# A change to a kernel

A Trainium2 kernel in raw Bass. Each change is traced through the code before it is run; then its result is given, and at the end why.

## The inputs

The reference program's inputs, by name, type and shape:

~~~text
x: float32 [4, 256, 256]
itok_BxS_13_99985: int32 [4, 256]
ctx_2048: float32 [4, 256, 256]
mask_BxS2_bk0: bool [4, 256]
L0_attn_q_w: float32 [256, 256]
L0_attn_q_b: float32 [256]
L0_attn_k_w: float32 [256, 256]
L0_attn_k_b: float32 [256]
L0_attn_v_w: float32 [256, 256]
L0_attn_v_b: float32 [256]
L0_attn_o_w: float32 [256, 256]
L0_attn_o_b: float32 [256]
L0_ffn_Wg: float32 [8, 256, 256]
L0_ffn_Wu: float32 [8, 256, 256]
L0_ffn_Wd: float32 [8, 256, 256]
L0_ffn_Wr: float32 [256, 8]
L0_ffn_temperature: float32 [1]
L1_attn_Wq: float32 [256, 256]
L1_attn_bq: float32 [256]
L1_attn_Wk: float32 [256, 256]
L1_attn_bk: float32 [256]
L1_attn_Wv: float32 [256, 256]
L1_attn_bv: float32 [256]
L1_ffn_gate_weight: float32 [8, 256]
L1_ffn_gate_up_weights: float32 [8, 352, 256]
L1_ffn_down_weights: float32 [8, 256, 176]
L1_ffn_shared_gate_up: float32 [704, 256]
L1_ffn_shared_down: float32 [256, 352]
~~~

## The kernel

This version passes the check below. Parts that the changes do not touch are left out, as marked.

~~~python
from contextlib import ExitStack
import numpy as np
import concourse.bass as bass
from concourse import mybir
F32 = mybir.dt.float32
F32R = mybir.dt.float32r
I32 = mybir.dt.int32
U32 = mybir.dt.uint32
U8 = mybir.dt.uint8
ALU = mybir.AluOpType
ACT = mybir.ActivationFunctionType
AXX = mybir.AxisListType.X
P = 128
# ... lines 14 to 23 left out
E0, EX, E1, F1 = 8, 4, 8, 176
FS = 2 * F1
CH_S = -(-FS // P)
CH_R = E1 * F1 // P
N1 = CH_R + CH_S
# ... lines 29 to 38 left out
CONST_W = P + BLK + GS + 8 + QH
U_F0, U_F1 = 2 * EX, 2 * EX + 2 * E0
S_F0, S_F1 = 2 * U_F0, 2 * U_F1
S_END = S_F1 + 2 * N1
W_X0, W_F0, W_X1 = KC * D, 3 * KC * D, 2 * KC * D
# ... lines 44 to 54 stand in the diff
def nth(n):
    return NORMS.index(n)
def unit_of(s):
# ... lines 58 to 63 stand in the diff
    return k % N1 >= CH_S
def routed_no(k):
    return sum(routed(j) for j in range(k))
LOADS = [("g", 0), ("d", 0), ("g", 1), ("d", 1), ("s", 0), ("g", 2), ("d", 2), ("g", 3)]
for m in range(4, 2 * E0):
    LOADS += [("g", m), ("d", m - 1)] + [("s", m // 2 - 1)] * (m in (4, 6, 8))
LOADS += [("d", 2 * E0 - 1)]
LOADS += [("f1", k) for k in range(2 * N1)]
LOADS.insert(LOADS.index(("f1", 6)), ("s", 4))
S_SLOT = {0: 17, 1: 21, 2: 25, 3: 46, 4: 50}
def g_at(s):
    if s == S_F0 - 6:
        return [("f0", 0)]
    if s < S_F1:
# ... lines 78 to 81 left out
    return [("f1", s - S_F1 + 3)] if s - S_F1 + 3 < 2 * N1 else []
def d_at(s):
    if s == S_F0 - 6:
        return [("f0", 0)]
    if s < S_F1:
# ... lines 87 to 90 left out
    return [("f1", s - S_F1 + 2)] if s - S_F1 + 2 < 2 * N1 else []
def decoder_program(nc, x_rows, x_cols, ids, pad_mask, w_attn0, w_attn1, bias_cols, bias_rows,
                    w_route, temperature, consts, pk_x0, pk_f0, pk_x1, pk_f1, out):
    with ExitStack() as ctx:
# ... lines 95 to 124 left out
        h_hi = sb("h_hi", [P, 2, 1024], F32R)
        h_lo = sb("h_lo", [P, 2, 1024], F32R)
        sil = sb("sil", [P, 2, 512])
        hraw = sb("hraw", [P, 2, 512])
# ... lines 129 to 175 left out
        sems = {}
        names = """in_x in_xT0 in_xT1 in_w0_kv in_w0_q in_w0_o in_small out_done wa_hi_done wa_lo_kv
# ... lines 178 to 180 left out
            hid_mul hid_hi hid_lo out_ready acc_done down_done sum_ps sum_added rt_ps rt_lg rt_sig
# ... lines 182 to 185 left out
            xw_hi xw_lo g_hi g_lo d_hi d_lo s_hi s_lo""".split()
# ... lines 187 to 227 left out
        def _(sp):
            xc = x_cols.rearrange("(c p) t -> p c t", p=P)
            sp.dma_start(q_buf[:, :, 0:512], xc[:, :, 0:512]).then_inc(sems["in_xT0"], 16)
            for name, cols in (("kv", slice(D, 3 * D)), ("q", slice(0, D))):
# ... lines 232 to 248 left out
            def load(kind, i):
# ... lines 250 to 261 left out
                elif kind == "s":
                    if i:
                        sp.wait_ge(sems["s_lo"], i)
# ... lines 265 to 268 left out
                else:
# ... lines 270 to 276 left out
                    sp.dma_start(pk_raw[:, a:a + W_F1], pk_f1[i % N1, :, :]).then_inc(raw1_sem[i % 3], 16)
# ... lines 278 to 289 left out
            for kind, i in LOADS:
# ... lines 291 to 294 left out
                elif (kind, i) == ("f1", N1 + 7):
# ... lines 296 to 300 left out
        def _(pe):
# ... lines 302 to 317 left out
            def transposes(n):
                h = n % 2
                for t in range(HT):
                    pe.wait_ge(sems["ln_done"], 4 * nth(n) + t + 1)
                    for c in range(KC):
                        m = pe.transpose(xt_bank(n, c)[:, t * P:(t + 1) * P],
                                         x_tok[:, HT * h + t, c * P:(c + 1) * P], ident)
                        if t == HT - 1:
                            m.then_inc(sems["xt_ps"], 1)
            def wait_x(n):
                pe.wait_ge(sems["xt_hi"], 2 + KC * (nth(n) + 1))
                pe.wait_ge(sems["xt_lo"], 2 + KC * (nth(n) + 1))
# ... lines 330 to 379 left out
            def a0_project(h):
                pe.wait_ge(sems["a0_aT_lo"], KC * (h + 1))
                for t in range(HT):
# ... lines 383 to 385 left out
                    for kc in range(KC):
                        a = kc * 512 + t * P
                        ah, al = h_hi[:, h, a:a + P], h_lo[:, h, a:a + P]
# ... lines 389 to 412 left out
            def weights(s):
                u, c = unit_of(s)
                if u < U_F0:
                    e = u % EX
                    return x0_pack(e, pk_hi, xp_hi), x0_pack(e, pk_lo, xp_lo), u // EX
                if u < U_F1:
                    m = u - U_F0
                    return g_part("f0", m, pk_hi), g_part("f0", m, pk_lo), m // E0
                m = u - U_F1
                return g_part("f1", m, pk_hi), g_part("f1", m, pk_lo), m // N1
            def product(s, o, col, width, at, fresh=None):
                wh, wl, h = weights(s)
                def w(kc):
                    a = col + kc * width + at
                    return wh[:, a:a + P], wl[:, a:a + P]
                return both_chunks(o, w, lambda kc: (x_half(xT_hi, kc, h), x_half(xT_lo, kc, h)), fresh)
            def gate(s):
                u, c = unit_of(s)
                if u < U_F0:
                    if u < EX and c == 0:
                        pe.wait_ge(sems["xw_lo"], u + 1)
                elif u < U_F1:
                    pe.wait_ge(sems["g_lo"], u - U_F0 + 1)
                else:
                    pe.wait_ge(sems["g_lo"], 2 * E0 + u - U_F1 + 1)
                first = {0: 0, 2 * EX: 1, S_F0: 2, S_F0 + 2 * E0: 3, S_F1: 8, S_F1 + N1: 9}.get(s)
                if s >= 2:
                    pe.wait_ge(sems["hid_mul"], s - 1)
                if u < U_F1:
                    product(s, bank[2 * c][:, :], 0, D, c * P, first).then_inc(sems["gate_ready"], 1)
                else:
                    product(s, bank[(3 * (u - U_F1)) % 4][:, :], 0, P, 0, first).then_inc(sems["gate_ready"], 1)
            def up(s):
                u, c = unit_of(s)
                if u < U_F0:
                    return
                if u < U_F1:
                    product(s, bank[2 * c + 1][:, :], KC * D, D, c * P).then_inc(sems["up_ready"], 1)
                    return
                m, h = u - U_F1, (u - U_F1) // N1
                if routed(m):
                    pe.wait_ge(sems["silu_done"], s)
                    if m % N1 == CH_S:
                        pe.wait_ge(sems["cwT_done"], h + 1)
                    pe.matmul(bank[(3 * m + 1) % 4][:, :], g_part("f1", m, pk_hi)[0:2 * E1, 2 * D:2 * D + P],
                              cwT[:, h * 512:(h + 1) * 512], start=True, stop=True).then_inc(sems["cw_ready"], 1)
                if m and routed(m - 1):
                    pe.wait_ge(sems["m1_done"], routed_no(m))
                else:
                    pe.wait_ge(sems["hid_mul"], s)
                product(s, bank[(3 * m + 2) % 4][:, :], D, P, 0).then_inc(sems["up_ready"], 1)
            def open_sums(h):
                if h:
                    pe.wait_ge(sems["sum_added"], 1)
                else:
                    pe.wait_ge(sems["acc_done"], 4 * U_F1)
# ... lines 469 to 471 left out
            def down(u):
                if u < U_F0:
                    e = u % EX
                    chunks, wh, wl = KC, x0_pack(e, pk_hi, xp_hi), x0_pack(e, pk_lo, xp_lo)
                elif u < U_F1:
                    m = u - U_F0
                    pe.wait_ge(sems["d_lo"], m + 1)
                    chunks, wh, wl = KC, d_part("f0", m, pk_hi), d_part("f0", m, pk_lo)
                else:
                    m = u - U_F1
                    if m % N1 == 0:
                        open_sums(m // N1)
                    pe.wait_ge(sems["d_lo"], 2 * E0 + m + 1)
                    chunks, wh, wl = 1, d_part("f1", m, pk_hi), d_part("f1", m, pk_lo)
                pe.wait_ge(sems["hid_lo"], 2 * (u + 1) if u < U_F1 else S_F1 + u - U_F1 + 1)
                if 1 <= u < U_F1:
                    pe.wait_ge(sems["acc_done"], 4 * u)
                closed = u < U_F1
# ... lines 490 to 497 stand in the diff
                        m_ = pe.matmul(o, hl, vh, start=False, stop=closed and kc == chunks - 1,
                                       skip_group_check=not closed)
                    if t % 2 and closed:
                        m_.then_inc(sems["out_ready"], 1)
                    elif t % 2 and m % N1 == N1 - 1:
                        m_.then_inc(sems["sum_ps"], 1)
                if not closed and m % N1 < N1 - 1:
                    m_.then_inc(sems["down_done"], 1)
            def route(n, router, m):
                h = n % 2
                wait_x(n)
                for t in range(HT):
                    o = bank[6][:, t * 2 * E0:(t + 1) * 2 * E0]
                    prods = [(x, kc) for kc in range(KC) for x in (xT_hi, xT_lo)]
                    for j, (x, kc) in enumerate(prods):
                        i = pe.matmul(o, x_tile(x, kc, HT * h + t), rw[:, kc, router, :, :],
# ... lines 514 to 524 stand in the diff
                    roll = ROLL * c
                    both_chunks(bank[6 + c][:, :], lambda kc: wa(kc, j * D + c * P, j * D + (c + 1) * P),
                                lambda kc: (x_half(xT_hi, kc, h, roll), x_half(xT_lo, kc, h, roll))
                                ).then_inc(sems["a1_k_ps" if j else "a1_q_ps"], 1)
# ... lines 529 to 539 left out
            def a1_scores(b):
                h = b // 2
                for r in range(2):
                    rows = slice(QH * HD * r, QH * HD * (r + 1))
# ... lines 544 to 553 left out
            def a1_values(T):
                for hd in range(HEADS):
                    c, r, e = hd // HC, hd // QH % 2, hd % QH
                    for j in range(NG):
                        rows = slice(j * GS, (j + 1) * GS)
# ... lines 559 to 580 left out
            def x1_read(b):
# ... lines 582 to 587 left out
                        wh, wl = (buf[:, b % 2, a:a + D] for buf in (xp_hi, xp_lo))
                        pe.matmul(o, ph, wh, start=kc == 0, stop=False)
                        pe.matmul(o, ph, wl, start=False, stop=False)
                        m = pe.matmul(o, pl, wh, start=False, stop=kc == KC - 1)
# ... lines 592 to 663 stand in the diff
                    attention(i, h)
            transposes(0)
# ... lines 666 to 683 stand in the diff
            A = nc.scalar.activation
            def xT_high(n, wrap=False):
                h = n % 2
                for c in range(KC):
                    act.wait_ge(sems["xt_ps"], KC * nth(n) + c + 1)
                    src = xt_bank(n, c)[:, :].rearrange("p (b s) -> p b s", b=2)
                    if wrap:
                        A(xT_hi[:, c, 2 * h:2 * h + 2, S:SX], src[:, :, 0:ROLL], ACT.Copy)
                    A(xT_hi[:, c, 2 * h:2 * h + 2, 0:S], src, ACT.Copy).then_inc(sems["xt_hi"], 1)
            def x_high(h):
                act.wait_ge(sems[f"in_xT{h}"], 16)
                A(xT_hi[:, :, 2 * h:2 * h + 2, 0:S],
                  q_buf[:, :, h * 512:(h + 1) * 512].rearrange("p c (b s) -> p c b s", b=2), ACT.Copy
                  ).then_inc(sems["xt_hi"], 1)
            def w_high(name, cols):
                act.wait_ge(sems[f"in_w0_{name}"], 16)
                A(wa_hi[:, :, cols], wa_raw[:, :, cols], ACT.Copy).then_inc(sems["wa_hi_done"], 1)
            def x0_high(e):
                act.wait_ge(sems[f"raw_x{e}"], 16)
                A(x0_pack(e, pk_hi, xp_hi), raw_x0(e), ACT.Copy).then_inc(sems["xw_hi"], 1)
            x_high(0)
            w_high("kv", slice(D, 3 * D))
            w_high("q", slice(0, D))
            x_high(1)
            act.wait_ge(sems["in_small"], 16 * 7)
            for h in range(2):
                act.wait_ge(sems["a0_kv"], HT * (h + 1))
                A(ek[:, HT * h:HT * (h + 1), :], k_tok[:, HT * h:HT * (h + 1), :], ACT.Exp).then_inc(sems["a0_ek"], 1)
                for c in range(KC):
                    act.wait_ge(sems["a0_q_ps"], KC * h + c + 1)
                    A(eq[:, c, h * 512:(h + 1) * 512], bank[2 * h + c][:, :], ACT.Exp,
                      bias=bcol[:, c:c + 1]).then_inc(sems["a0_eq"], 1)
            w_high("o", slice(3 * D, 4 * D))
            A(rw[:, :, :, 0, :], rw_raw[:, :, :].rearrange("p c (r e) -> p c r e", e=E0), ACT.Copy
              ).then_inc(sems["small_ready"], 1)
            x0_high(0)
            for h in range(2):
                for c in range(KC):
                    act.wait_ge(sems["a0_aT_ps"], KC * h + c + 1)
                    A(h_hi[:, h, c * 512:(c + 1) * 512], bank[2 * h + c][:, :], ACT.Copy).then_inc(sems["a0_aT_hi"], 1)
                x0_high(1 + h)
            x0_high(3)
            def silu(s):
                u, c = unit_of(s)
                src = bank[2 * c] if u < U_F1 else bank[(3 * (u - U_F1)) % 4]
                act.wait_ge(sems["gate_ready"], s + 1)
                if s >= 2:
                    act.wait_ge(sems["hid_mul"], s - 1)
                A(sil[:, s % 2, :], src[:, :], ACT.Silu).then_inc(sems["silu_done"], 1)
# ... lines 733 to 744 stand in the diff
                else:
                    act.wait_ge(sems["down_done"], k - k // N1 + 1)
            def g_high(kind, i):
                raw, landed, n = raw_g(kind, i)
                act.wait_ge(landed, n)
                if kind == "f0" and i == 1:
                    act.wait_ge(sems["out_ready"], out_no(EX + 1))
                elif kind == "f0" and i >= 2:
                    act.wait_ge(sems["up_ready"], up_no(S_F0 + 2 * (i - 2) + 1))
                elif kind == "f1":
                    act.wait_ge(sems["up_ready"], up_no(S_F1 - 3 if i == 0 else S_F1 - 1 if i < 3 else S_F1 + i - 3))
                A(g_part(kind, i, pk_hi), raw, ACT.Copy).then_inc(sems["g_hi"], 1)
            def d_high(kind, i):
                raw, landed, n = raw_d(kind, i)
                act.wait_ge(landed, n)
                if kind == "f0" and i >= 2:
                    act.wait_ge(sems["out_ready"], out_no(U_F0 + i - 2))
                elif kind == "f1" and i < 4:
                    act.wait_ge(sems["out_ready"], out_no(U_F1 - 2 + i // 2))
                elif kind == "f1":
                    down_taken(i - 4)
                A(d_part(kind, i, pk_hi), raw, ACT.Copy).then_inc(sems["d_hi"], 1)
            def s_high(i):
                act.wait_ge(sems["raw_s"], 16 * (i + 1))
                if i == 0:
                    act.wait_ge(sems["a0_o_ps"], 4)
                    A(wa_hi[:, :, 0:3 * D], s_raw[:, :].rearrange("p (c n) -> p c n", c=KC), ACT.Copy
                      ).then_inc(sems["s_hi"], 1)
                    return
                if i == 1:
                    act.wait_ge(sems["out_ready"], out_no(U_F0 - 1))
                elif i >= 3:
                    act.wait_ge(sems["x1_o_ps"], i - 2)
# ... lines 778 to 789 stand in the diff
            def a1_keys(h):
                act.wait_ge(sems["bk_ready"], 1)
                act.wait_ge(sems["a1_k_ps"], KC * h + 2)
                if h:
# ... lines 794 to 796 left out
                for e in range(QH):
                    m = A(to[:, :, e, :], of, ACT.Identity, bias=bk_four[:, e:e + 1], scale=of_four[:, e:e + 1])
                m.then_inc(sems["a1_kx1"], 1)
            def x1_high(b):
                act.wait_ge(sems["x1_pT_ps"], b + 1)
                if b:
                    act.wait_ge(sems["x1_o_ps"], b)
# ... lines 804 to 838 stand in the diff
                    attention(i, h)
            xT_high(0)
# ... lines 841 to 848 stand in the diff
                    g_high(kind, i)
                for i in S_SLOT:
                    if S_SLOT[i] == s:
                        s_high(i)
                beside(2 * s + 1)
# ... lines 854 to 856 left out
        def _(pool):
# ... lines 858 to 862 left out
            def rstd_of(n):
                h = n % 2
                pool.wait_ge(sems["ln_var"], nth(n) + 1)
                pool.tensor_tensor(rstd[:, HT * h:HT * (h + 1)], var_e[:, HT * h:HT * (h + 1)], mhalf[:, :],
                                   ALU.pow).then_inc(sems["ln_rstd"], 1)
# ... lines 868 to 878 left out
            w_low(2, slice(0, D))
# ... lines 880 to 884 left out
            w_low(3, slice(3 * D, 4 * D))
            pool.wait_ge(sems["small_ready"], 1)
            link(pool.tensor_tensor(rw[:, :, :, 1, :], rw_raw[:, :, :].rearrange("p c (r e) -> p c r e", e=E0),
                                    rw[:, :, :, 0, :].bitcast(F32), ALU.subtract))
# ... lines 889 to 902 stand in the diff
                pool.wait_ge(sems["g_hi"], n)
                pool.tensor_tensor(g_part(kind, i, pk_lo)[:, 0:w], raw_g(kind, i)[0][:, 0:w],
                                   g_part(kind, i, pk_hi)[:, 0:w].bitcast(F32), ALU.subtract).then_inc(sems["g_lo"], 1)
            def s_low(i):
                pool.wait_ge(sems["s_hi"], i + 1)
                if i == 0:
                    pool.tensor_tensor(wa_lo[:, :, 0:3 * D], s_raw[:, :].rearrange("p (c n) -> p c n", c=KC),
                                       wa_hi[:, :, 0:3 * D].bitcast(F32), ALU.subtract).then_inc(sems["s_lo"], 1)
                else:
                    j = (i - 1) % 2
                    pool.tensor_tensor(xp_lo[:, j, :], s_raw[:, 0:W_X1], xp_hi[:, j, :].bitcast(F32),
                                       ALU.subtract).then_inc(sems["s_lo"], 1)
# ... lines 915 to 924 left out
                pool.wait_ge(sems[f"a1_oroll{h}"], 48)
                pool.tensor_tensor(x_tok[:, t0:t1, P:D], x_tok[:, t0:t1, P:D], o_roll[:, t0:t1, :],
                                   ALU.add).then_inc(sems["a1_res"], 1)
            def attention(i, h):
# ... lines 929 to 944 stand in the diff
                for i, h in steps_at(ATTN, pos):
                    attention(i, h)
            for s in range(S_END):
                beside(2 * s)
# ... lines 949 to 951 left out
                    pool.memset(v1[:, :, :, HD:HD + 1], 1.0).then_inc(sems["v_ones"], 1)
                for kind, i in g_at(s):
                    g_low(kind, i)
                for i in S_SLOT:
# ... lines 956 to 962 stand in the diff
        def _(dve):
            links = [0]
            def link(ins):
                links[0] += 1
# ... lines 967 to 969 left out
            def norm_stats(n):
                h = n % 2
                t0 = HT * h
                for t in range(HT):
                    m = dve.bn_stats(stats[:, t, :], x_tok[:, t0 + t, :])
                link(m)
                for t in range(HT):
                    m = dve.bn_aggr(mv[:, t0 + t, :], stats[:, t, :])
                link(m)
                TS(var_e[:, t0:t0 + HT], mv[:, t0:t0 + HT, 1], LN_EPS, None, ALU.add).then_inc(sems["ln_var"], 1)
            def norm_apply(n):
                t0 = HT * (n % 2)
                dve.wait_ge(sems["ln_rstd"], nth(n) + 1)
                for t in range(HT):
                    T = t0 + t
                    TS(x_tok[:, T, :], x_tok[:, T, :], mv[:, T, 0:1], rstd[:, T:T + 1],
                       ALU.subtract, ALU.mult).then_inc(sems["ln_done"], 1)
            def norm(n):
                norm_stats(n)
                norm_apply(n)
            def xT_low(n, wrap=False):
                h = n % 2
                for c in range(KC):
                    dve.wait_ge(sems["xt_hi"], 2 + KC * nth(n) + c + 1)
                    src = xt_bank(n, c)[:, :].rearrange("p (b s) -> p b s", b=2)
                    hb = slice(2 * h, 2 * h + 2)
                    if wrap:
                        TT(xT_lo[:, c, hb, S:SX], src[:, :, 0:ROLL], xT_hi[:, c, hb, 0:ROLL].bitcast(F32), ALU.subtract)
                    TT(xT_lo[:, c, hb, 0:S], src, xT_hi[:, c, hb, 0:S].bitcast(F32), ALU.subtract
                       ).then_inc(sems["xt_lo"], 1)
            def top2(score, h):
                tiles = range(HT * h, HT * (h + 1))
                q = slice(HT * h, HT * (h + 1))
# ... lines 1003 to 1058 left out
            def a0_query_features(h):
                q = slice(h * 512, (h + 1) * 512)
# ... lines 1061 to 1090 left out
            def a0_low(h):
                for c in range(KC):
                    dve.wait_ge(sems["a0_aT_hi"], KC * h + c + 1)
                    q = slice(c * 512, (c + 1) * 512)
                    TT(h_lo[:, h, q], bank[2 * h + c][:, :], h_hi[:, h, q].bitcast(F32), ALU.subtract
                       ).then_inc(sems["a0_aT_lo"], 1)
            def a0_residual(h):
                for j in range(2):
                    dve.wait_ge(sems["a0_o_ps"], 2 * h + j + 1)
                    T = HT * h + 2 * j
                    v = x_tok[:, T:T + 2, :].rearrange("p t d -> p (t d)")
                    TT(v, bank[4 + 2 * h + j][:, :], v, ALU.add).then_inc(sems["a0_res"], 1)
                dve.wait_ge(sems["a0_res"], 2 * (h + 1))
# ... lines 1104 to 1111 left out
            a0_state(1)
            a0_low(0)
            a0_divide(1)
            first_constants()
            dve.wait_ge(sems["a0_xb"], 1)
# ... lines 1117 to 1125 stand in the diff
                if s >= 2:
                    dve.wait_ge(sems["hid_lo"], s - 1)
                dve.wait_ge(sems["silu_done"], s + 1)
                if u < U_F0:
                    other = bank[2 * c]
                elif u < U_F1:
                    dve.wait_ge(sems["up_ready"], up_no(s))
                    other = bank[2 * c + 1]
                else:
                    k = u - U_F1
                    if routed(k):
                        n = routed_no(k) + 1
                        dve.wait_ge(sems["cw_ready"], n)
                        TT(sil[:, r, :], bank[(3 * k + 1) % 4][:, :], sil[:, r, :], ALU.mult).then_inc(sems["m1_done"], 1)
                        dve.wait_ge(sems["m1_done"], n)
                    dve.wait_ge(sems["up_ready"], up_no(s))
                    other = bank[(3 * k + 2) % 4]
                TT(hraw[:, r, :], other[:, :], sil[:, r, :], ALU.mult).then_inc(sems["hid_mul"], 1)
            def add(u):
                if u < U_F0:
                    weights, e, h = route0, u % EX, u // EX
                else:
                    weights, e, h = gold, (u - U_F0) % E0, (u - U_F0) // E0
                if u % (EX if u < U_F0 else E0):
                    dve.wait_ge(sems["acc_done"], 4 * u)
                for t in range(HT):
                    T = HT * h + t
                    if t % 2 == 0:
                        dve.wait_ge(sems["out_ready"], out_no(u) - 1 + t // 2)
# ... lines 1155 to 1162 left out
            def logits(m, scale_ap):
# ... lines 1164 to 1166 left out
                if scale_ap is None:
                    dve.tensor_reduce(lg[:, t0:t0 + HT, :], src, axis=AXX, op=ALU.add).then_inc(sems["rt_lg"], 1)
                    dve.wait_ge(sems["rt_lg"], m + 1)
                else:
                    link(dve.tensor_reduce(lg[:, t0:t0 + HT, :], src, axis=AXX, op=ALU.add))
                    TS(lg[:, t0:t0 + HT, :], lg[:, t0:t0 + HT, :], scale_ap, None, ALU.mult
                       ).then_inc(sems["rt_lg"], 1)
            def gold_weights(h):
                q = slice(HT * h, HT * (h + 1))
# ... lines 1176 to 1192 left out
                total(s1[:, q], wz[:, q, :])
                link(TS(s1[:, q], s1[:, q], 1e-8, None, ALU.max))
                link(dve.reciprocal(s2[:, q], s1[:, q]))
                link(TT(gold[:, q, :], wz[:, q, :], per_token(s2[:, q]), ALU.mult))
            def golden(i, h):
# ... lines 1198 to 1214 stand in the diff
                    dve.wait_ge(sems["a1_q_ps"], KC * h + c + 1)
                    TS(q_buf[:, c, h * 512:(h + 1) * 512], bank[6 + c][:, :], bcol[:, 2 + c:3 + c], None, ALU.add
                       ).then_inc(sems["a1_q"], 1)
            def a1_keys(h):
                dve.wait_ge(sems["a1_k_ps"], KC * h + 1)
# ... lines 1220 to 1266 left out
            def x1_low(b):
# ... lines 1268 to 1270 left out
                q = slice(2 * b, 2 * b + 2)
# ... lines 1272 to 1279 left out
                            ALU.mult, ALU.add)
                m.then_inc(sems["x1_out"], 1)
            def attention(i, h):
                T0 = HT * h
# ... lines 1284 to 1339 stand in the diff
                    link(TT(fb[:, q, :], fb[:, q, :], per_token(s1[:, q]), ALU.mult))
                    top2(fb, h)
                    link(TT(fb[:, q, :], fb[:, q, :], pick[:, q, :], ALU.mult))
                    link(dve.tensor_copy(cw_r[:, q, :], fb[:, q, :]))
# ... lines 1344 to 1346 left out
            def last_add(h):
                for j in range(2):
                    dve.wait_ge(sems["sum_ps"], 2 * h + j + 1)
                    T = HT * h + 2 * j
                    v = x_tok[:, T:T + 2, :].rearrange("p t d -> p (t d)")
                    m = TT(v, bank[4 + j][:, :], v, ALU.add)
# ... lines 1353 to 1371 stand in the diff
                    add(u)
                elif c == 1 and 0 < u < U_F1 and u != U_F0 + E0:
                    add(u - 1)
# ... lines 1375 to 1383 stand in the diff
def kernel(**inputs):
    import concourse.bacc as bacc
    from concourse.bass_utils import run_bass_kernel_spmd
    a = {k: np.asarray(v) for k, v in inputs.items()}
# ... lines 1388 to 1413 left out
    gate, up, down = (np.zeros((rows, D), f) for _ in range(3))
# ... lines 1415 to 1418 left out
    up[0:FS] = sgu[FS:]
    down[0:FS] = sdn.T
    gate[ns:] = gu[:, 0:F1].reshape(nr, D)
    up[ns:] = gu[:, F1:].reshape(nr, D)
    down[ns:] = dn.transpose(0, 2, 1).reshape(nr, D)
# ... lines 1424 to 1427 left out
    pk_f1 = np.stack([np.concatenate([chunked(gate[j * P:(j + 1) * P].T).reshape(P, -1),
                                      chunked(up[j * P:(j + 1) * P].T).reshape(P, -1),
                                      sel[j], down[j * P:(j + 1) * P]], 1) for j in range(rows // P)])
# ... lines 1431 to 1442 left out
~~~

## The check

Each version is built for the chip and then run in the instruction-level simulator with its race detector on. The run must end, and the outputs must be finite and agree with the reference within bounds. A version can fail by a data race, a semaphore race, a deadlock, NaN or inf, wrong values, a read of memory that it has not written, or a refusal by the build. The simulator fills memory that was never written with NaN and refuses most reads of bytes that still belong to an earlier tile.

## Change 1, to the kernel above

~~~diff
--- before.py
+++ after.py
@@ -44,11 +44,12 @@
 G_F0, D_F0 = 2 * KC * D, KC * D
 G_F1, GLO_F1, D_F1 = 2 * D + P, 2 * D, D
 W_F1 = G_F1 + D_F1
-ATTN = ({0: 65, 1: 67, 2: 68, 3: 69, 4: 70, 5: 71, 6: 72, 7: 73, 8: 75, 9: 77, 10: 78, 11: 80, 12: 83, 13: 84, 14: 86,
-         15: 87, 16: 88, 17: 91, 18: 92, 19: 93, 20: 97},
-        {0: 95, 1: 98, 2: 99, 3: 100, 4: 101, 5: 102, 6: 103, 7: 104, 8: 106, 9: 108, 10: 109, 11: 112, 12: 115, 13: 116,
-         14: 118, 15: 119, 16: 120, 17: 123, 18: 123, 19: 124, 20: 128})
-GOLDEN = ({0: 19, 1: 21, 2: 23, 3: 25, 4: 27}, {0: 35, 1: 39, 2: 41, 3: 43, 4: 45})
+ATTN = ({0: 65, 1: 66, 2: 68, 3: 70, 4: 71, 5: 73, 6: 74, 7: 75, 8: 76, 9: 78, 10: 79, 11: 80, 12: 82, 13: 83, 14: 86,
+         15: 87, 16: 89, 17: 91, 18: 92, 19: 93, 20: 94, 21: 95, 22: 96, 23: 97, 24: 100},
+        {0: 96, 1: 97, 2: 99, 3: 101, 4: 102, 5: 104, 6: 105, 7: 106, 8: 107, 9: 109, 10: 111, 11: 112, 12: 114, 13: 115,
+         14: 118, 15: 119, 16: 120, 17: 121, 18: 122, 19: 123, 20: 123, 21: 123, 22: 124, 23: 125, 24: 129})
+GOLDEN = ({0: 19, 1: 21, 2: 25, 3: 33, 4: 34, 5: 35}, {0: 38, 1: 40, 2: 43, 3: 49, 4: 51, 5: 53})
+FIRST = ({}, {0: 1, 1: 3, 2: 6})
 def steps_at(table, pos):
     return [(i, h) for h in range(2) for i, at in sorted(table[h].items()) if at == pos]
 NORMS = (0, 1, 2, 3, 4, 6, 8, 5, 7, 9, 10, 11)
@@ -58,6 +59,8 @@
     return (s // 2, s % 2) if s < S_F1 else (U_F1 + s - S_F1, 0)
 def up_no(s):
     return s - S_F0 + 1
+def place(u, c):
+    return (u % 2, c) if u < U_F1 else ((u - U_F1) // 2 % 2, u % 2)
 def out_no(u):
     return 2 * (u + 1)
 def routed(k):
@@ -490,8 +493,9 @@
                 for t in range(HT):
                     o = bank[4 + t // 2][:, (t % 2) * D:(t % 2 + 1) * D]
                     for kc in range(chunks):
-                        a = kc * 512 + t * P
-                        hh, hl = h_hi[:, u % 2, a:a + P], h_lo[:, u % 2, a:a + P]
+                        row, at = place(u, kc)
+                        a = at * 512 + t * P
+                        hh, hl = h_hi[:, row, a:a + P], h_lo[:, row, a:a + P]
                         vh, vl = wh[:, kc * D:(kc + 1) * D], wl[:, kc * D:(kc + 1) * D]
                         pe.matmul(o, hh, vh, start=closed and kc == 0, stop=False, skip_group_check=not closed)
                         pe.matmul(o, hh, vl, start=False, stop=False, skip_group_check=not closed)
@@ -514,11 +518,11 @@
                                       start=j == 0, stop=j == len(prods) - 1)
                 i.then_inc(sems["rt_ps"], 1)
             def golden(i, h):
-                if i == 1:
+                if i == 2:
                     if h:
                         pe.wait_ge(sems["rt_lg"], 1)
                     transposes(2 + h)
-                elif i == 2:
+                elif i == 3:
                     route(2 + h, 0, h)
             def a1_project(h, j):
                 for c in range(KC):
@@ -592,72 +596,76 @@
                 m.then_inc(sems["x1_o_ps"], 1)
             def attention(i, h):
                 T0 = HT * h
-                if i == 1:
+                if i == 2:
+                    pe.wait_ge(sems["rt_lg"], 2 + h)
+                    transposes(4 + h)
+                elif i == 3:
+                    wait_x(4 + h)
+                    pe.wait_ge(sems["s_lo"], 1)
                     if h:
                         pe.wait_ge(sems["cwT_done"], 1)
-                    else:
-                        pe.wait_ge(sems["rt_lg"], 2)
-                    transposes(4 + h)
-                elif i == 2:
-                    wait_x(4 + h)
-                    pe.wait_ge(sems["s_lo"], 1)
                     a1_project(h, 0)
-                elif i == 3:
+                elif i == 4:
                     pe.wait_ge(sems["a1_q"], KC * (h + 1))
                     a1_project(h, 1)
-                elif i == 4:
+                elif i == 5:
                     pe.wait_ge(sems["a1_kx0"], h + 1)
                     pe.wait_ge(sems["a1_kx1"], h + 1)
                     a1_value(T0)
                     a1_value(T0 + 1)
-                elif i == 5:
+                elif i == 6:
                     for T in (T0 + 2, T0 + 3):
                         pe.wait_ge(sems["a1_v"], T - 1)
                         a1_value(T)
-                elif i == 6:
+                elif i == 7:
                     pe.wait_ge(sems["a1_v"], T0 + HT)
                     a1_scores(2 * h)
-                elif i == 7:
+                elif i == 8:
                     pe.wait_ge(sems["a1_s"], 2 * h + 1)
                     a1_scores(2 * h + 1)
-                elif i == 9:
+                elif i == 10:
                     pe.wait_ge(sems["v_ones"], 1)
                     pe.wait_ge(sems["a1_s"], 2 * h + 2)
                     pe.wait_ge(sems["a1_pT"], 2 * h + 1)
                     a1_values(T0)
                     a1_values(T0 + 1)
-                elif i == 10:
+                elif i == 11:
                     pe.wait_ge(sems["a1_pT"], 2 * h + 2)
                     for T in (T0 + 2, T0 + 3):
                         pe.wait_ge(sems["a1_o"], T - 1)
                         a1_values(T)
-                elif i == 12:
+                elif i == 14:
                     pe.wait_ge(sems["a1_o"], T0 + HT)
                     transposes(6 + h)
-                elif i == 13:
+                elif i == 15:
                     wait_x(6 + h)
                     for b in (2 * h, 2 * h + 1):
                         pe.wait_ge(sems["s_lo"], 2 + b)
                         x1_scores(b)
-                elif i == 14:
+                elif i == 16:
                     x1_transpose(2 * h)
-                elif i == 15:
+                elif i == 17:
                     pe.wait_ge(sems["x1_s"], 2 * h + 2)
                     x1_read(2 * h)
                     x1_transpose(2 * h + 1)
-                elif i == 16:
+                elif i == 18:
                     pe.wait_ge(sems["x1_out"], 2 * h + 1)
                     x1_read(2 * h + 1)
-                elif i == 17:
+                elif i == 21:
                     transposes(8 + h)
-                elif i == 18:
+                elif i == 22:
                     route(8 + h, 1, 2 + h)
-                elif i == 20:
+                elif i == 24:
                     pe.wait_ge(sems["rt_stack"], h + 1)
+                    if h == 0:
+                        wait_x(5)
                     for t in range(HT):
                         m = pe.transpose(bank[7][0:2 * E1, t * P:(t + 1) * P], stack[:, T0 + t, :], ident)
                     m.then_inc(sems["cwT_ps"], 1)
             def beside(pos):
+                for i, h in steps_at(FIRST, pos):
+                    if i == 2:
+                        transposes(h)
                 for i, h in steps_at(GOLDEN, pos):
                     golden(i, h)
                 for i, h in steps_at(ATTN, pos):
@@ -666,18 +674,19 @@
             for s in range(S_END):
                 u, c = unit_of(s)
                 gate(s)
-                if s == 0:
-                    transposes(1)
+                beside(2 * s)
+                up(s)
                 if s == S_F0 + 2 * E0:
                     down(u - 1)
-                beside(2 * s)
-                up(s)
                 if s == S_F1 - 1:
                     down(u - 1)
                     down(u)
-                elif (c == 1 and u > 0 and u != U_F0 + E0) or u > U_F1:
+                elif c == 1 and u > 0 and u != U_F0 + E0:
                     down(u - 1)
+                elif u >= U_F1 + 2:
+                    down(u - 2)
                 beside(2 * s + 1)
+            down(U_F1 + 2 * N1 - 2)
             down(U_F1 + 2 * N1 - 1)
         @block.scalar
         def _(act):
@@ -733,12 +742,14 @@
             def hidden_high(s):
                 u, c = unit_of(s)
                 act.wait_ge(sems["hid_mul"], s + 1)
-                if u >= 2 and c == 0:
-                    if u < U_F1 + 2:
-                        act.wait_ge(sems["out_ready"], out_no(u - 2))
-                    else:
-                        down_taken(u - U_F1 - 2)
-                A(h_hi[:, u % 2, c * 512:(c + 1) * 512], hraw[:, s % 2, :], ACT.Copy).then_inc(sems["hid_hi"], 1)
+                if 2 <= u < U_F1 and c == 0:
+                    act.wait_ge(sems["out_ready"], out_no(u - 2))
+                elif U_F1 <= u < U_F1 + 4:
+                    act.wait_ge(sems["out_ready"], out_no(U_F1 - 2 + (u - U_F1) // 2))
+                elif u >= U_F1 + 4:
+                    down_taken(u - U_F1 - 4)
+                row, at = place(u, c)
+                A(h_hi[:, row, at * 512:(at + 1) * 512], hraw[:, s % 2, :], ACT.Copy).then_inc(sems["hid_hi"], 1)
             def down_taken(k):
                 if k % N1 == N1 - 1:
                     act.wait_ge(sems["sum_ps"], 2 * (k // N1 + 1))
@@ -778,12 +789,12 @@
                 A(xp_hi[:, (i - 1) % 2, :], s_raw[:, 0:W_X1], ACT.Copy).then_inc(sems["s_hi"], 1)
             def golden(i, h):
                 q = slice(HT * h, HT * (h + 1))
-                if i == 1:
+                if i == 2:
                     xT_high(2 + h)
-                elif i == 2:
+                elif i == 3:
                     act.wait_ge(sems["rt_lg"], h + 1)
                     A(inh[:, q, :], lg[:, q, :], ACT.Sigmoid).then_inc(sems["rt_sig"], 1)
-                elif i == 3:
+                elif i == 4:
                     act.wait_ge(sems["rt_dist"], h + 1)
                     A(wz[:, q, :], dist[:, q, :], ACT.Exp, scale=-10.0)
                     A(fb[:, q, :], dist[:, q, :], ACT.Exp, scale=-1.0 / 0.3).then_inc(sems["rt_exp"], 1)
@@ -804,35 +815,38 @@
                 A(pr_hi[:, :, :].rearrange("p t d -> p (t d)"), bank[6][:, :], ACT.Copy).then_inc(sems["x1_pT_hi"], 1)
             def attention(i, h):
                 T0 = HT * h
-                if i == 1:
+                if i == 2:
                     xT_high(4 + h, wrap=True)
-                elif i == 3:
+                elif i == 4:
                     a1_keys(h)
-                elif i == 8:
+                elif i == 9:
                     for b in range(2):
                         act.wait_ge(sems["a1_sub"], 2 * h + b + 1)
                         A(sm_pair[:, b, :], sm_pair[:, b, :], ACT.Exp).then_inc(sems["a1_exp"], 1)
-                elif i == 12:
+                elif i == 14:
                     xT_high(6 + h)
-                elif i == 13:
+                elif i == 15:
                     for T in range(T0, T0 + HT):
                         act.wait_ge(sems["x1_max"], T // 2 + 1)
                         A(sm[:, T % 4, 0:D], sm[:, T % 4, 0:D], ACT.Exp, bias=mx[:, T, 0:1],
                           accum_out=rs[:, T, 0:1]).then_inc(sems["x1_exp"], 1)
-                elif i == 14:
+                elif i == 16:
                     x1_high(2 * h)
-                elif i == 15:
+                elif i == 17:
                     x1_high(2 * h + 1)
-                elif i == 17:
+                elif i == 21:
                     xT_high(8 + h)
-                elif i == 18:
+                elif i == 22:
                     q = slice(T0, T0 + HT)
                     act.wait_ge(sems["rt_dist"], 3 + h)
                     A(fb[:, q, :], inh[:, q, :], ACT.Exp).then_inc(sems["rt_exp1"], 1)
-                elif i == 20:
+                elif i == 24:
                     act.wait_ge(sems["cwT_ps"], h + 1)
                     A(cwT[:, h * 512:(h + 1) * 512], bank[7][0:2 * E1, :], ACT.Copy).then_inc(sems["cwT_done"], 1)
             def beside(pos):
+                for i, h in steps_at(FIRST, pos):
+                    if i == 2:
+                        xT_high(h)
                 for i, h in steps_at(GOLDEN, pos):
                     golden(i, h)
                 for i, h in steps_at(ATTN, pos):
@@ -841,8 +855,6 @@
             for s in range(S_END):
                 u, c = unit_of(s)
                 silu(s)
-                if s == 0:
-                    xT_high(1)
                 beside(2 * s)
                 hidden_high(s)
                 for kind, i in g_at(s):
@@ -889,14 +901,14 @@
             x0_low(0)
             x0_low(1)
             rstd_of(0)
-            rstd_of(1)
             x0_low(2)
             x0_low(3)
             def hidden_low(s):
                 u, c = unit_of(s)
                 pool.wait_ge(sems["hid_hi"], s + 1)
-                q = slice(c * 512, (c + 1) * 512)
-                pool.tensor_tensor(h_lo[:, u % 2, q], hraw[:, s % 2, :], h_hi[:, u % 2, q].bitcast(F32),
+                row, at = place(u, c)
+                q = slice(at * 512, (at + 1) * 512)
+                pool.tensor_tensor(h_lo[:, row, q], hraw[:, s % 2, :], h_hi[:, row, q].bitcast(F32),
                                    ALU.subtract).then_inc(sems["hid_lo"], 1)
             def g_low(kind, i):
                 w, n = (G_F0, i + 1) if kind == "f0" else (GLO_F1, 2 * E0 + i + 1)
@@ -929,16 +941,19 @@
                 T0 = HT * h
                 if i == 0:
                     rstd_of(4 + h)
-                elif i == 6:
+                elif i == 7:
                     a1_shift(2 * h)
-                elif i == 7:
+                elif i == 8:
                     a1_shift(2 * h + 1)
-                elif i == 11:
+                elif i == 12:
                     a1_residual(h)
                     rstd_of(6 + h)
-                elif i == 16:
+                elif i == 19:
                     rstd_of(8 + h)
             def beside(pos):
+                for i, h in steps_at(FIRST, pos):
+                    if i == 0:
+                        rstd_of(h)
                 for i, h in steps_at(GOLDEN, pos):
                     if i == 0:
                         rstd_of(2 + h)
@@ -956,7 +971,7 @@
                     if S_SLOT[i] == s:
                         s_low(i)
                 beside(2 * s + 1)
-                if s == S_F1 + N1 + 1:
+                if s == S_F1 + N1 + 2:
                     rstd_of(10)
             rstd_of(11)
         @block.vector
@@ -1117,9 +1132,7 @@
             a0_low(1)
             a0_residual(0)
             norm(0)
-            a0_residual(1)
             xT_low(0)
-            norm(1)
             def hidden(s):
                 u, c = unit_of(s)
                 r = s % 2
@@ -1198,17 +1211,19 @@
                 q = slice(HT * h, HT * (h + 1))
                 if i == 0:
                     added(U_F0 - 1 if h else EX - 1)
-                    norm(2 + h)
+                    norm_stats(2 + h)
                 elif i == 1:
+                    norm_apply(2 + h)
+                elif i == 2:
                     xT_low(2 + h)
-                elif i == 2:
+                elif i == 3:
                     logits(h, temp[:, 1:2])
-                elif i == 3:
+                elif i == 4:
                     dve.wait_ge(sems["rt_sig"], h + 1)
                     link(TS(zone[:, q, :], inh[:, q, :], -1.0, float(GOLD_C), ALU.mult, ALU.add))
                     STT(dist[:, q, :], inh[:, q, :], float(GOLD_C), zone[:, q, :], ALU.subtract, ALU.max
                         ).then_inc(sems["rt_dist"], 1)
-                elif i == 4:
+                elif i == 5:
                     gold_weights(h)
             def a1_queries(h):
                 for c in range(KC):
@@ -1284,56 +1299,63 @@
                 q = slice(T0, T0 + HT)
                 if i == 0:
                     added(U_F0 + E0 * (h + 1) - 1)
-                    norm(4 + h)
+                    norm_stats(4 + h)
                 elif i == 1:
+                    norm_apply(4 + h)
+                elif i == 2:
                     xT_low(4 + h, wrap=True)
-                elif i == 2:
+                elif i == 3:
                     a1_queries(h)
-                elif i == 3:
+                elif i == 4:
                     a1_keys(h)
-                elif i == 4:
+                elif i == 5:
                     a1_value(T0)
                     a1_value(T0 + 1)
-                elif i == 5:
+                elif i == 6:
                     a1_value(T0 + 2)
                     a1_value(T0 + 3)
-                elif i == 6:
+                elif i == 7:
                     a1_soft(2 * h)
-                elif i == 7:
+                elif i == 8:
                     a1_soft(2 * h + 1)
-                elif i == 8:
+                elif i == 9:
                     a1_turn(2 * h)
                     a1_turn(2 * h + 1)
-                elif i == 9:
+                elif i == 10:
                     a1_out(T0)
                     a1_out(T0 + 1)
-                elif i == 10:
+                elif i == 11:
                     a1_out(T0 + 2)
                     a1_out(T0 + 3)
-                elif i == 11:
+                elif i == 12:
                     dve.wait_ge(sems["a1_res"], 2 * (h + 1))
-                    norm(6 + h)
-                elif i == 12:
+                    norm_stats(6 + h)
+                elif i == 13:
+                    norm_apply(6 + h)
+                elif i == 14:
                     xT_low(6 + h)
-                elif i == 13:
+                elif i == 15:
                     x1_mask(2 * h)
                     x1_mask(2 * h + 1)
-                elif i == 14:
+                elif i == 16:
                     x1_low(2 * h)
-                elif i == 15:
+                elif i == 17:
                     x1_add(2 * h)
                     x1_low(2 * h + 1)
-                elif i == 16:
+                elif i == 18:
                     x1_add(2 * h + 1)
                     dve.wait_ge(sems["x1_out"], 2 * h + 2)
-                    norm(8 + h)
-                elif i == 17:
+                elif i == 19:
+                    norm_stats(8 + h)
+                elif i == 20:
+                    norm_apply(8 + h)
+                elif i == 21:
                     xT_low(8 + h)
-                elif i == 18:
+                elif i == 22:
                     logits(2 + h, None)
                     link(dve.tensor_reduce(s1[:, q], lg[:, q, :], axis=AXX, op=ALU.max))
                     TT(inh[:, q, :], lg[:, q, :], per_token(s1[:, q]), ALU.subtract).then_inc(sems["rt_dist"], 1)
-                elif i == 19:
+                elif i == 23:
                     dve.wait_ge(sems["rt_exp1"], h + 1)
                     total(s2[:, q], fb[:, q, :])
                     link(dve.reciprocal(s1[:, q], s2[:, q]))
@@ -1353,19 +1375,25 @@
                 m.then_inc(sems["sum_added"], 1)
                 dve.wait_ge(sems["sum_added"], h + 1)
             def beside(pos):
+                for i, h in steps_at(FIRST, pos):
+                    if i == 0:
+                        a0_residual(h)
+                        norm_stats(h)
+                    elif i == 1:
+                        norm_apply(h)
+                    else:
+                        xT_low(h)
                 for i, h in steps_at(GOLDEN, pos):
                     golden(i, h)
                 for i, h in steps_at(ATTN, pos):
                     attention(i, h)
             for s in range(S_END):
                 u, c = unit_of(s)
-                if s == 0:
-                    xT_low(1)
+                beside(2 * s)
+                hidden(s)
                 if s == S_F0 + 2 * E0:
                     add(u - 1)
-                beside(2 * s)
-                hidden(s)
-                if s == 27:
+                if s == 20:
                     later_constants()
                 if s == S_F1 - 1:
                     add(u - 1)
@@ -1375,9 +1403,9 @@
                 beside(2 * s + 1)
                 for kind, i in d_at(s):
                     d_low(kind, i)
-                if s == S_F1 + N1:
+                if s == S_F1 + N1 + 1:
                     last_add(0)
-                if s == S_F1 + N1 + 1:
+                if s == S_F1 + N1 + 2:
                     norm(10)
             last_add(1)
             norm(11)
~~~

### Trace

1. The hunks, in order.
   - Tables: ATTN and GOLDEN are renumbered and FIRST is new.
   - `place(u, c)` picks the row and half of `h_hi`/`h_lo`. It is used in PE `down`, ACT `hidden_high` and Pool `hidden_low`.
   - PE golden and attention are renumbered. The `cwT_done` wait moves to i == 3, `rt_lg` becomes `2 + h`, and `wait_x(5)` guards bank 7.
   - PE loop: `transposes(1)` moves to position 6, `down(15)` follows `up(32)`, and the f1 downs lag two units.
   - ACT: `hidden_high` has new waits, and `xT_high(1)` moves.
   - Pool: `rstd_of(1)` moves to position 1 and `rstd_of(10)` to s = 64.
   - DVE: norms are split into stats and apply. `a0_residual(1)` moves to position 1, `later_constants` from 27 to 20, `last_add(0)` to 63 and `norm(10)` to 64.

2. Constants: N1 = 11 + 3 = 14, U_F0 = 8, U_F1 = 24, S_F0 = 16, S_F1 = 48, S_END = 76.

3. `place` for f1: u = 24 gives (0,0), 25 (0,1), 26 (1,0), 27 (1,1), 28 (0,0), and 51 (1,1). This is a ring of four. Since `a = at * 512 + t * P`, the end is at most 1024, inside `[P, 2, 1024]`. For u < 24 it returns (u % 2, c), the old address. `down` passes kc as c, and with `chunks = 1` gets the same slot.

4. Is a ring slot still being read when it is rewritten? u = 24 and 25 wait for `out_no(22)` = 46, and row 0 was last unit 22's. u = 26 and 27 wait for `out_no(23)` = 48. u = 28 waits for `down_taken(0)`, which is `down_done >= 1`. u = 41 waits for `down_taken(13)`, `sum_ps >= 2`. u = 42 waits for k = 14, `down_done >= 14`; the increments are m = 0..12 (13), then m = 14. u = 51 waits for k = 23, value 23; increments through m = 23 are 13 + 10 = 23. Pool follows through `hid_hi >= s + 1`, so `h_lo` is covered by the same wait.

5. Does PE run every down once? s = 47 gives downs 22 and 23, s = 48 and 49 none, s = 50 down(24), s = 75 down(49), then `U_F1 + 2 * N1 - 2` = 50 and 51. Around 32: s = 31 down(14), s = 32 down(15), s = 33 excluded, s = 35 down(16). The DVE adds match: 14 at s = 31, 15 at 32, 16 at 35, 22 and 23 at 47.

6. Can the lag deadlock? `hidden_high(52)` needs down m = 0, issued at PE s = 50. For f1 with i >= 4, `d_high(i)` waits for `down_taken(i - 4)`. With i = s - 46 in `d_at`, that is m = s - 50, exactly the down PE issues at the end of s. That down needs `hid_lo` of step s - 2 and `d_lo` of m, made at step m + 46 = s - 4 (for m = 0 at step 47 = s - 3). The ACT call line is left out; if it stands at the same s as `d_low`, there is no cycle.

7. The half boundary. PE issues down m = 13 at s = 63 and m = 14 at s = 64. `open_sums(1)` waits for `sum_added >= 1`. DVE runs `last_add(0)` at the end of s = 63, waiting for `sum_ps` 1 and 2 from m = 13. PE reaches m = 13 after `up(63)`, which needs earlier DVE work only. `norm(10)` at 64 meets `rstd_of(10)` at Pool's s = 64. The SP action before load f1 21 is mostly left out. If it waits for norm 10, f1 21 is first used at s = 66, so there is slack.

8. Order of norms in the counters. DVE stats: 0 before the loop, 1 at position 1, 2 at 19, 3 at 38, 4 at 65, 6 at 82, 8 at 93, 5 at 96, 7 at 114, 9 at 123, then 10 and 11. This is NORMS exactly. Pool positions are the same: 1, 19, 38, 65, 82, 93, 96, 114, 123.

9. Does x_tok change between stats and apply?
   - Norm 1, 1 to 3: the first add is at s = 3.
   - Norm 2, 19 to 21: add(3) precedes 19 and add(4) comes at s = 11.
   - Norm 3, 38 to 40: add(8) at s = 19 writes half 0, while norm 3 is half 1.
   - Norm 4, 65 to 66: add(15) precedes 65.
   - Norm 6: the adds are in half 1.
   - After add(23) at s = 47 none remain.
   `mv` and `rstd` are sliced by half, and `norm_apply` waits for `ln_rstd`, which follows the stats through `ln_var`.

10. FIRST, traced. DVE position 1 follows hidden(0), and Pool position 1 does rstd_of(1). DVE position 3 applies. PE position 6 transposes after gate(3), whose wait is `hid_mul >= 2`, already given. ACT position 6 follows silu(3), and DVE xT_low(1) precedes hidden(3). hidden(3) needs `hid_lo >= 2` only. No cycle. gate(8) uses fresh = 1 for x(1), ready at s = 3. `xt_bank` is left out. If it named banks 4 and 5 for n = 1, down(0) at s = 3 would meet unread data; later waits point at banks 6 and 7, whose `a0_residual(1)` reads precede `ln_done` of norm 1.

11. Golden. The route at 33, sigmoid, dist at 34, exp at 34 and weights at 35 are each waited for (`rt_lg`, `rt_sig`, `rt_dist`, `rt_exp`). ACT's exp at 34 precedes hidden_high(17), and DVE hidden(17) needs only silu(17) and `hid_lo >= 16`. `gold` half 0 is ready at s = 17, before add(8) at 19; half 1 is ready at s = 26, before add(16) at 35.

12. The removed wait before transposes(5). PE order is now route(8) at 96, transposes(5) at 99, the cwT transposes at 100, a1_project at 101. Bank 6 is read by logits(2), and `rt_lg >= 3` covers it. Bank 7 gets cwT only after `wait_x(5)`, which covers both the ACT and DVE reads. The next bank 7 write waits for `cwT_done >= 1`. DVE and ACT serve transposes(5) at 99, before ACT needs `cwT_ps` at 100. For h = 1, `rt_stack >= 2` follows route(9), which already did wait_x(9).

13. cwT deadlines: m = 3 is s = 51, against position 100 (s = 50). m = 17 is s = 65, against 129 (s = 64, after up). xT half 1 is replaced at 123, and gate(62) waits for x(9). Steps 19, 20 and 21 at 123 run in sorted order on DVE; Pool's 19 and PE's and ACT's 21 share the position.

14. S slots: s_high(3) at 46 waits for `x1_o_ps >= 1`, from x1_read(0) at 91 (s = 45). s_high(4) at 50 waits for 2, from position 92. PE at 87 needs `s_lo >= 3`, made at s = 25.

15. `later_constants` at s = 20 instead of 27: its body is left out. Its printed consumer is `bk_ready` at a1_keys, position 71, which gains slack. Whether its inputs or targets are shared with golden h = 1 cannot be read here.

16. Weighing: no printed line fails. The riskiest new accesses are the bank 7 cwT transposes behind transposes(5), closed by `wait_x(5)`, and the four-slot ring, closed by `down_taken(u - U_F1 - 4)`. What remains is unseen: the ACT call line of `d_high`, most of the SP action before load f1 21, `xt_bank` for n = 1 and the body of `later_constants`. The forecast is a pass.

Verdict before the run: it passes the check (chance of passing: 77 in 100).

### Result

The version passed the check. It also gave the right result on a Trainium2 chip.

## Why change 1 passed

A near version deadlocked:

~~~text
DeadlockException: Deadlock detected!
simulate(): machine quiescent with 26 timeline(s) still parked — deadlock:
  core 0 I-167: parked on SemWait { wait: SyncWait { sync_type: semaphore, id: 207, ant_name: Some("d_lo"), wait_mode: sem_ge_imm, wait_value: Some(20), wait_reg: None }, receive_overhead_ns: 0 }
  core 0 I-2336: parked on SemWait { wait: SyncWait { sync_type: semaphore, id: 157, ant_name: Some("cwT_done"), wait_mode: sem_ge_imm, wait_value: Some(1), wait_reg: None }, receive_overhead_ns: 12 }
[cut]
~~~

From that version to this one (the hunks that bear on the fault; 14 others are left out):

~~~diff
--- before.py
+++ after.py
@@ -45,9 +45,10 @@
 G_F1, GLO_F1, D_F1 = 2 * D + P, 2 * D, D
 W_F1 = G_F1 + D_F1
-ATTN = ({0: 64, 1: 65, 2: 68, 3: 70, 4: 71, 5: 73, 6: 74, 7: 75, 8: 76, 9: 78, 10: 79, 11: 80, 12: 83, 13: 84, 14: 86,
-         15: 87, 16: 89, 17: 91, 18: 92, 19: 93, 20: 94, 21: 95, 22: 96, 23: 97, 24: 101},
-        {0: 95, 1: 96, 2: 99, 3: 101, 4: 102, 5: 104, 6: 105, 7: 106, 8: 107, 9: 109, 10: 110, 11: 111, 12: 114, 13: 115,
-         14: 117, 15: 118, 16: 120, 17: 121, 18: 122, 19: 123, 20: 123, 21: 123, 22: 124, 23: 125, 24: 129})
-GOLDEN = ({0: 19, 1: 20, 2: 22, 3: 33, 4: 34, 5: 35}, {0: 36, 1: 37, 2: 40, 3: 49, 4: 51, 5: 53})
+ATTN = ({0: 65, 1: 66, 2: 68, 3: 70, 4: 71, 5: 73, 6: 74, 7: 75, 8: 76, 9: 78, 10: 79, 11: 80, 12: 82, 13: 83, 14: 86,
+         15: 87, 16: 89, 17: 91, 18: 92, 19: 93, 20: 94, 21: 95, 22: 96, 23: 97, 24: 100},
+        {0: 96, 1: 97, 2: 99, 3: 101, 4: 102, 5: 104, 6: 105, 7: 106, 8: 107, 9: 109, 10: 111, 11: 112, 12: 114, 13: 115,
+         14: 118, 15: 119, 16: 120, 17: 121, 18: 122, 19: 123, 20: 123, 21: 123, 22: 124, 23: 125, 24: 129})
+GOLDEN = ({0: 19, 1: 21, 2: 25, 3: 33, 4: 34, 5: 35}, {0: 38, 1: 40, 2: 43, 3: 49, 4: 51, 5: 53})
+FIRST = ({}, {0: 1, 1: 3, 2: 6})
 def steps_at(table, pos):
     return [(i, h) for h in range(2) for i, at in sorted(table[h].items()) if at == pos]
@@ -594,12 +598,11 @@
                 T0 = HT * h
                 if i == 2:
-                    if h:
-                        pe.wait_ge(sems["cwT_done"], 1)
-                    else:
-                        pe.wait_ge(sems["rt_lg"], 2)
+                    pe.wait_ge(sems["rt_lg"], 2 + h)
                     transposes(4 + h)
                 elif i == 3:
                     wait_x(4 + h)
                     pe.wait_ge(sems["s_lo"], 1)
+                    if h:
+                        pe.wait_ge(sems["cwT_done"], 1)
                     a1_project(h, 0)
                 elif i == 4:
@@ -655,8 +658,13 @@
                 elif i == 24:
                     pe.wait_ge(sems["rt_stack"], h + 1)
+                    if h == 0:
+                        wait_x(5)
                     for t in range(HT):
                         m = pe.transpose(bank[7][0:2 * E1, t * P:(t + 1) * P], stack[:, T0 + t, :], ident)
                     m.then_inc(sems["cwT_ps"], 1)
             def beside(pos):
+                for i, h in steps_at(FIRST, pos):
+                    if i == 2:
+                        transposes(h)
                 for i, h in steps_at(GOLDEN, pos):
                     golden(i, h)
~~~

The easiest place to break was PE's order around `cwT`. ACT increments `cwT_done` only after `pe.transpose(bank[7][0:2 * E1, ...` increments `cwT_ps`. PE issues in program order, so any `cwT_done >= 1` wait must stand behind those transposes. This rule comes from the code.

The near version put `pe.wait_ge(sems["cwT_done"], 1)` at h = 1, i == 2, position 99. Its cwT transposes were at h = 0, i = 24, position 101, so PE waited for work further down its own queue. The message shows I-2336 parked on `cwT_done` at 1. I-167 is parked on `d_lo` at 20, likely a dependent load: DVE's `d_low` for f1 unit 3 (2·8 + 3 + 1 = 20) runs after `beside(99)` at s = 49, where `xT_low(5)` also depends on the stuck PE.

Here position 99 waits for `rt_lg` at `2 + h` = 3 and, inside `transposes(5)`, for `ln_done`, but no longer for `cwT_done`. The transposes run at 100, and the `cwT_done` wait stands at i == 3, position 101. Since `transposes(5)` now precedes the cwT transposes, `wait_x(5)` makes ACT's and DVE's reads finish first. `xt_bank` is left out, so the shared bank 7 is likely, not shown. Dropping only `wait_x(5)` was not run. The old kernel was protected by its order with the `cwT_done` wait in between: cwT at 97, the wait and `transposes(5)` at 98.

The trace in hindsight. The forecast was right. Step 12 decided it: 99, 100, 101 on PE, the moved `cwT_done` wait, and `wait_x(5)`; step 13 added the deadline at s = 51.

Step 11 is false where it says "DVE hidden(17) needs only silu(17) and `hid_lo >= 16`". For s = 17, u = 8 = U_F0, so `hidden` also waits for `up_ready` at `up_no(17)` = 2. No cycle follows, since PE has no golden step at 34 and goes from gate(17) to up(17). Step 10 has the same kind of slip where it says "hidden(3) needs `hid_lo >= 2` only": `hidden` also waits for `silu_done` at s + 1 = 4. That is harmless, since ACT issues silu(3) before its position 6.

Steps 6, 7, 10 and 15 touched left-out lines: the `d_high` call, the SP action, `xt_bank` for n = 1, and the body of `later_constants`. The pass shows that none of them fails in the simulator, and the chip run gave the right result.

To carry over. When interleaved steps on an in-order queue are renumbered, check for every moved wait that each instruction of that same queue leading to its increment stands earlier on it. If the wait also guarded a shared PSUM bank, check that another wait covers the new order.
